# A change to a kernel

A Trainium2 kernel in raw Bass. Each change is traced through the code before it is run; then its result is given, and at the end why.

## The inputs

The reference program's inputs, by name, type and shape:

~~~text
L0_attn_x: float32 [4, 2048, 256]
L0_attn_w_qkv: float32 [768, 256]
L0_attn_w_out: float32 [256, 256]
L0_ffn_w_router: float32 [8, 256]
L0_ffn_w_gate: float32 [512, 256]
L0_ffn_w_down: float32 [8, 256, 512]
L0_c: float32 [4, 256]
L0_wmod: float32 [256, 1536]
~~~

## The kernel

This version passes the check below. Parts that the changes do not touch are left out, as marked.

~~~python
from contextlib import ExitStack
import concourse.bass as bass
from concourse import mybir
F32 = mybir.dt.float32
BF16 = mybir.dt.bfloat16
F32R = mybir.dt.float32r
I32 = mybir.dt.int32
ALU = mybir.AluOpType
ACT = mybir.ActivationFunctionType
AX_X = mybir.AxisListType.X
P = 128
D = 256
DC = D // P
H = 16
DH = D // H
HC = H // DC
VW = 32
SW = DH + 1
SPLIT = ((0, 0), (0, 1), (1, 0))
BATCH = 4
SEQ = 2048
TOK = BATCH * SEQ
TILES = TOK // P
GT = 4
GROUPS = TILES // GT
GW = GT * P
E = 8
F = 512
FC = F // P
CAP = 1280
SLOTS = E * CAP
ROW = D + 4 + D
BW = 256
BS = CAP // BW
BIG = 1.0e5
LN_EPS = 1e-5
DEN_EPS = 1e-6
NR = 29
def adaln_block(nc, x, wqkv, wo, wr, wg, wd, c, wmod, out, xe, mod_rows):
    with ExitStack() as ctx:
        def sb(name, shape, dt=F32):
            return ctx.enter_context(nc.sbuf_tensor(name, shape, dt))
        def ps(name):
            return ctx.enter_context(nc.psum_tensor(name, [P, 512], F32))
        def sem(name):
            return ctx.enter_context(nc.semaphore(name))
        X = sb("X", [P, TILES, D])
        QT = sb("QT", [P, 2, DC, GW])
        QM = sb("QM", [P, 2, 2, DC, P])
        KT = sb("KT", [P, 2, DC, GW])
        VA = sb("VA", [P, 2, GT, H, SW])
# ... lines 52 to 56 left out
        EX = sb("EX", [P, 2, GW])
# ... lines 58 to 63 left out
        w_qkv = sb("w_qkv", [P, 2, DC, 3 * D], F32R)
        w_o = sb("w_o", [P, DC, D])
        w_r = sb("w_r", [P, DC, 32])
        lgT = sb("lgT", [P, P])
        w_g = sb("w_g", [P, 2, DC, F], F32R)
        cT = sb("cT", [P, DC, BATCH])
        cS = sb("cS", [P, DC, BATCH])
        saca = sb("saca", [P, 2 * DC, BATCH])
        MB = sb("MB", [P, BATCH, 3, D])
        ident = sb("ident", [P, P])
        tri = sb("tri", [P, 2, P])
        before = sb("before", [P, P], BF16)
# ... lines 76 to 123 left out
        with ExitStack() as attention:
            Sm = attention.enter_context(nc.sbuf_tensor("Sm", [P, 2, H, P], F32))
        QS = sb("QS", [P, 2, FC, BW], F32R)
        KS = sb("KS", [P, 2, DC, BW], F32R)
        VS = sb("VS", [P, 2, DC, BW], F32R)
        w_d_lo = sb("w_d_lo", [P, FC, D], F32R)
        Smf = Sm[:].rearrange("p a h i -> p (a h i)")
        tmp, sgn = (KT[0:BATCH, 1, i, :].rearrange("p (k d) -> p k d", k=2) for i in range(2))
        wmod_sb = Smf[:, 0:DC * 6 * D].rearrange("p (a n) -> p a n", a=DC)
        KTf = KT[:].rearrange("p a c n -> p (a c n)")
        QTf = QT[:].rearrange("p a c n -> p (a c n)")
        EXf = EX[:].rearrange("p a n -> p (a n)")
        Hf = Hrow[:].rearrange("p a t r -> p (a t r)")
        w_qkv_raw = Hf[:, 0:DC * 3 * D].rearrange("p (c n) -> p c n", c=DC)
        mod12 = Hf[0:BATCH, 2048:2048 + 4 * D].rearrange("p (k d) -> p k d", k=4)
        w_g_raw = h2T[:]
        hT_raw = N1[:].rearrange("p t d -> p (t d)").rearrange("p (c n) -> p c n", c=DC)
        VAf = VA[:].rearrange("p a t h w -> p (a t h w)")
# ... lines 142 to 147 left out
        WD = [[wq_flat[:, k * 1024:(k + 1) * 1024].rearrange("p (f n) -> p f n", f=FC) for k in range(2)],
# ... lines 149 to 151 left out
        XT = [a.rearrange("p (k c n) -> p k c n", k=2, c=DC)
# ... lines 153 to 156 left out
        PJ = [ps("PJ0"), ps("PJ1")]
        SCW = ctx.enter_context(nc.psum_tensor("SCW", [P, 4, 512], F32))
        MA, MD, *SC = (SCW[:, k, :] for k in range(4))
        OB = ps("OB")
        SB = ps("SB")
        lg_ps = PJ[1][:, P:2 * P].rearrange("p (t w) -> p t w", t=GT)
        pos_ps = PJ[1][:, 0:GT * E].rearrange("p (t e) -> p t e", t=GT)
        x_in = [sem("x_in0"), sem("x_in1")]
        w_in = sem("w_in")
        wq_in = sem("wq_in")
        wm_in = [sem("wm_in_sa_ca"), sem("wm_in_rest")]
# ... lines 168 to 173 left out
        mod_mm = sem("mod_mm")
        mod_ev = sem("mod_ev")
        mb_ev = sem("mb_ev")
        gate_fix = sem("gate_fix")
        gb_in = [sem("gb_in0"), sem("gb_in1")]
        mb_in = sem("mb_in")
# ... lines 180 to 222 left out
        h2t_done = sem("h2t_done")
        wr_zero = sem("wr_zero")
        lgt_full = sem("lgt_full")
        lgt_done = sem("lgt_done")
# ... lines 227 to 232 left out
        rested = sem("rested")
        sent = [sem("sent0"), sem("sent1")]
        rows_in = [sem(f"rows_in{i}") for i in range(BS)]
        wd_in = [sem("wd_in0"), sem("wd_in1")]
        xt_full = sem("xt_full")
        xt_hi = sem("xt_hi")
        xt_lo = sem("xt_lo")
        wd_hi = sem("wd_hi")
        wd_lo = sem("wd_lo")
        gate_full = sem("gate_full")
        silu_done = sem("silu_done")
        hid_hi = sem("hid_hi")
        hid_lo = sem("hid_lo")
        y_full = sem("y_full")
        meta = sem("meta")
        ys_done = sem("ys_done")
        y_sent = [sem("y_sent0"), sem("y_sent1")]
        stored = sem("stored")
        N_CONST = 16
        block = ctx.enter_context(nc.Block())
        def at_least(eng, s, n):
            if not (isinstance(n, int) and n <= 0):
                eng.wait_ge(s, n)
        def run_slots(eng, slot, early=None):
            for it in (-1, 0, 1):
                for j in range(8):
                    slot(it, j, it * 8 + j)
                    if early and it == -1:
                        early(j)
            with eng.Fori(2, TILES // 8 - 1) as it:
                for j in range(8):
                    slot(it, j, 24 + j)
            for it in (TILES // 8 - 1, TILES // 8):
                for j in range(8):
                    slot(it, j, it * 8 + j)
            for j in range(2):
                slot(TILES // 8 + 1, j, TILES + 8 + j)
        def tile_ok(n):
            return 0 <= n < TILES
        def group_ok(n):
            return 0 <= n < GROUPS
        def halves(it, back):
            return (it - back) // 2 if isinstance(it, int) else (it - back) // 2
        def headslot(r):
            return [2 * r, 2 * r + 1]
        @block.sync
        def _(sp):
            xg = x.rearrange("(g t p) d -> g p t d", t=GT, p=P)
            sp.dma_start(X[:, 0:GT, :], xg[0]).then_inc(x_in[0], 16)
            sp.dma_start(wmod_sb[:, :, 2 * D:6 * D], wmod[:, :, 2 * D:6 * D]).then_inc(wm_in[1], 16)
            sp.dma_start(X[:, GT:2 * GT, :], xg[1]).then_inc(x_in[1], 16)
            sp.wait_ge(gate_fix, 5)
            sp.dma_start(mod_rows, mod12.rearrange("p k d -> p (k d)")).then_inc(mb_in, 16)
            sp.wait_ge(mb_in, 16)
            sp.dma_start(MB[:].rearrange("p b k d -> p b (k d)"),
                         mod_rows[:, 0:3 * D].unsqueeze(0).to_broadcast([P, BATCH, 3 * D])).then_inc(mb_in, 16)
            with sp.Fori(1, GROUPS // 2) as i:
                for k in range(2):
                    sp.wait_ge(x_in[k], i * 16)
                    sp.dma_start(X[:, bass.ds(i * (2 * GT) + k * GT, GT), :],
                                 x[bass.ds((i * 2 + k) * GW, GW), :].rearrange("(t p) d -> p t d", p=P)
                                 ).then_inc(x_in[k], 16)
            def leave(i, k):
                g = i * 2 + k
                sp.wait_ge(x1_done, g * GT + GT)
                sp.dma_start(out[bass.ds(g * GW, GW), :].rearrange("(t p) d -> p t d", p=P),
                             X[:, bass.ds(g * GT, GT), :]).then_inc(stored, 16)
                at_least(sp, sent[k], i * 128)
                sp.dma_start(Hrow[:, k, :, D + 4:ROW],
                             mod_rows[bass.ds(i // 2, 1), 3 * D:4 * D].unsqueeze(1).to_broadcast([P, GT, D])
                             ).then_inc(gb_in[k], 16)
            sp.wait_ge(w_lo, 1)
            for k in range(2):
                leave(0, k)
            with sp.Fori(1, GROUPS // 2) as i:
                for k in range(2):
                    leave(i, k)
            def load_wd(ep, k, n):
                if n >= 1:
                    sp.wait_ge(wd_hi, ep * 2 + k - 1)
                    sp.wait_ge(wd_lo, ep * 2 + k - 1)
                sp.dma_start(WD_raw[k].rearrange("p f n -> p (f n)"),
                             wd[bass.ds((ep * 2 + k) * P, P), :]).then_inc(wd_in[k], 16)
            sp.wait_ge(last_rows, 1)
            sp.wait_ge(h2t_done, 2 * GROUPS)
            load_wd(0, 0, 0)
            for k in range(2):
                sp.wait_ge(sent[k], 128 * (GROUPS // 2))
            sp.wait_ge(av_done, TILES)
            sp.wait_ge(route, NR * GROUPS)
            def load_rows(ep, s, n):
                S = ep * (2 * BS) + s
                if n >= BS:
                    sp.wait_ge(ys_done, 2 * (S - BS) + 2)
                sp.dma_start(Xr[s % BS],
                             xe[bass.ds(S * BW, BW), :].rearrange("(a p) r -> p a r", p=P)
                             ).then_inc(rows_in[s % BS], 16)
            def expert_pair(ep, n):
                for s in range(2 * BS):
                    if s % BS == 0 and not (n == 0 and s == 0):
                        load_wd(ep, s // BS, n)
                    load_rows(ep, s, 10 * n + s)
            expert_pair(0, 0)
            with sp.Fori(1, E // 2) as ep:
                expert_pair(ep, 1)
        @block.gpsimd
        def _(pool):
            pool.memset(w_r[:], 0.0).then_inc(wr_zero, 1)
            pool.memset(erow[:], 0.0).then_inc(fills, 1)
            pool.memset(ident[:], 1.0).then_inc(fills, 1)
# ... lines 343 to 379 left out
            def breather(k):
                pool.tensor_tensor(idle[:, k:k + 1], mhalf[:, 0:1], mhalf[:, 0:1], ALU.add).then_inc(breath, 1)
            def slot_(it, j, n):
                T = it * 8 + j
                G = it * 2 + j // 4
                gn, q, gp, tp = n // 4, j % 4, (j // 4) % 2, j % 2
                leaving = q < 2 and group_ok(gn - 3)
                if leaving and q == 0:
# ... lines 388 to 390 left out
                    pool.tensor_tensor(idle[:, 5:6], mhalf[:, 0:1], mhalf[:, 0:1], ALU.add).then_inc(rested, 1)
                    if gn - 3 == GROUPS - 1:
                        pool.wait_ge(last_rows, 1)
                    if gn == 3:
                        pool.wait_ge(init_out, 16)
                def modulate():
# ... lines 397 to 410 left out
                    for t in (2 * q - 4, 2 * q - 3):
                        pool.tensor_tensor(Hrow[:, hp, t, 0:D], Hrow[:, hp, t, 0:D],
                                           MB[:, bass.ds(b, 1), 1, :].rearrange("p a d -> p (a d)"),
                                           ALU.add).then_inc(h2_done, 1)
                if q == 3 and group_ok(gn - 1) and gn != GROUPS:
                    modulate()
                def send(t):
                    for k in range(2):
                        pool.indirect_dma_start(
                            xe, bass.IndirectOffsetOnAxis(sloti[:, 1 - gp, k, t:t + 1], 0), Hrow[:, 1 - gp, t, :], None,
                            bounds_check=SLOTS - 1, oob_is_err=False).then_inc(sent[1 - gp], 16)
                if leaving and gn != GROUPS:
                    send(2 * q)
                if q == 0 and group_ok(gn + 1) and gn >= 0:
# ... lines 425 to 428 left out
                def deviations(rs, vp, nm, nb, s_vp, s_pow, s_rstd, count):
                    pool.wait_ge(s_vp, count)
                    pool.tensor_tensor(rs[:], vp[:], mhalf[:], ALU.pow).then_inc(s_pow, 1)
                    pool.wait_ge(s_pow, count)
                    pool.tensor_tensor(nb[:], nm[:], rs[:], ALU.mult).then_inc(s_rstd, 1)
                if q == 2 and group_ok(gn - 1) and gn != GROUPS:
                    deviations(rs2, vp2, nm2, nb2, vpe2, pow2, rstd2, G)
                if q == 2 and group_ok(gn + 2):
                    deviations(rs1, vp1, nm1, nb1, vpe1, pow1, rstd1, G + 3)
                if tile_ok(n - 1):
                    pool.wait_ge(og_done, T)
                    xt = X[:, bass.ds(T - 1, 1), :].rearrange("p a d -> p (a d)")
                    pool.tensor_tensor(xt, xt, og[:], ALU.add).then_inc(x1_done, 1)
                if q == 1 and gn == GROUPS:
                    deviations(rs2, vp2, nm2, nb2, vpe2, pow2, rstd2, G)
                if q == 2 and group_ok(gn - 1) and gn != GROUPS:
                    modulate()
                if leaving and gn != GROUPS:
                    send(2 * q + 1)
                if leaving and q == 1 and gn == GROUPS:
                    for t in range(GT):
                        send(t)
            pool.wait_ge(consts, N_CONST)
            run_slots(pool, slot_)
            def down_lo(ep, k):
                pool.wait_ge(wd_hi, ep * 2 + k + 1)
                pool.tensor_tensor(WD[k][1], WD_raw[k], WD[k][0].bitcast(F32), ALU.subtract).then_inc(wd_lo, 1)
            def give_back(ep, s, n):
                S = ep * (2 * BS) + s
                if s % BS == 2 and not (n >= 100 and s >= BS):
                    down_lo(*((ep, 1) if s < BS else (ep + 1, 0)))
                if s % BS == 0 and n >= 1:
                    pool.wait_ge(y_sent[0], 32 * (ep * BS + (s + 1) // 2))
                    pool.wait_ge(y_sent[1], 32 * (ep * BS + s // 2))
                pool.wait_ge(breath, 4 * (GROUPS - 1) + S)
                pool.wait_ge(ys_done, 2 * S + 2)
                breather(4)
                for a in range(2):
                    pool.indirect_dma_start(
                        out, bass.IndirectOffsetOnAxis(desti[s % 2][:, a:a + 1], 0), Ys[s % 2][:, a, :], None,
                        bounds_check=TOK - 1, oob_is_err=False, compute_op=ALU.add).then_inc(y_sent[s % 2], 16)
            down_lo(0, 0)
            pool.wait_ge(stored, 16 * GROUPS)
            for s in range(2 * BS):
                give_back(0, s, s)
            with pool.Fori(1, E // 2 - 1) as ep:
                for s in range(2 * BS):
                    give_back(ep, s, 10)
            for s in range(2 * BS):
                give_back(E // 2 - 1, s, 100)
            for k in range(2):
                pool.wait_ge(y_sent[k], 32 * (E * BS // 2))
        @block.scalar
        def _(act):
            act.dma_start(cT[:], c).then_inc(c_in, 16)
            act.dma_start(wmod_sb[:, :, 0:2 * D], wmod[:, :, 0:2 * D]).then_inc(wm_in[0], 16)
            act.dma_start(w_qkv_raw, wqkv).then_inc(wq_in, 16)
            act.wait_ge(wr_zero, 1)
            for dst, src in ((w_o[:], wo), (w_r[:, :, 0:E], wr), (w_g_raw, wg)):
                act.dma_start(dst, src).then_inc(w_in, 16)
            act.wait_ge(c_in, 16)
            act.activation(cS[:], cT[:], ACT.Silu).then_inc(c_silu, 1)
            act.wait_ge(wq_in, 16)
            act.activation(w_qkv[:, 0], w_qkv_raw, ACT.Copy).then_inc(w_hi, 1)
            def early(j):
                if j == 3:
                    act.wait_ge(mod_mm, 1)
                    act.activation(saca[:, 0:DC, :], MA[:, 0:DC * BATCH].rearrange("p (a b) -> p a b", a=DC),
                                   ACT.Copy).then_inc(mod_ev, 1)
                    act.activation(saca[:, DC:2 * DC, :],
                                   MA[:, DC * BATCH:2 * DC * BATCH].rearrange("p (a b) -> p a b", a=DC),
                                   ACT.Copy, bias=1.0).then_inc(mod_ev, 1)
                    act.wait_ge(mod_ev, 2)
                if j == 4:
                    act.wait_ge(w_in, 48)
                    act.activation(w_g[:, 0], w_g_raw, ACT.Copy).then_inc(w_hi, 1)
                    act.wait_ge(consts, N_CONST)
                    act.dma_start(xe[:, 0:D + 4].rearrange("(p n) r -> p n r", p=P),
                                  erow[:].to_broadcast([P, SLOTS // P, D + 4])).then_inc(init_out, 16)
            def stage1_transposed(it, G, cidx, bcol):
                N = G + 1
                act.wait_ge(pj_full, 8 * N + 2)
                act.activation(hT_raw[:, cidx, :], PJ[cidx][:], ACT.Identity,
                               scale=saca[:, DC + cidx, bass.ds(bcol, 1)],
                               bias=saca[:, cidx, bass.ds(bcol, 1)]).then_inc(h_raw, 1)
            def stage1_hi(G, cidx):
                N = G + 1
                act.wait_ge(h_raw, 2 * N + cidx + 1)
                act.activation(hT[:, 0, cidx, :], hT_raw[:, cidx, :], ACT.Copy).then_inc(h_hi, 1)
            def stage1_qk(G, m, npar, n_next):
                N = G + 1
                act.wait_ge(pj_full, 8 * N + m + 3)
                if n_next >= 1 or m >= 2:
                    act.wait_ge(phi_done, 4 * N + m - 1)
                if n_next >= 2:
                    act.wait_ge(av_done, 4 * (N - 1))
                dst = QT if m < 2 else KT
                act.activation(EX[:, m % 2, :], PJ[m % 2][:], ACT.Exp)
                act.activation(dst[:, npar, m % 2, :], PJ[m % 2][:], ACT.Relu).then_inc(pj_read, 1)
            def normalise(dst, t, xt, rs, nb, s_ready):
                act.activation(dst, X[:, bass.ds(xt, 1), :].rearrange("p a d -> p (a d)"), ACT.Identity,
                               scale=rs[:, t:t + 1], bias=nb[:, t:t + 1]).then_inc(s_ready, 1)
            def ln2_norm(it, G, gn, gp):
                act.wait_ge(rstd2, G)
                if gn == GROUPS:
                    act.wait_ge(h_lo, 2 * GROUPS)
                elif gn >= 2:
                    act.wait_ge(h2_scaled, 4 * (G - 1))
                for t in range(GT):
                    normalise(N1[:, t, :] if gn == GROUPS else N2[:, t, :], t, (G - 1) * GT + t, rs2, nb2, n2_ready)
            def ln1_norm(G, gl):
                L = G + 2
                act.wait_ge(rstd1, L + 1)
                if gl >= 1:
                    act.wait_ge(h_lo, 2 * L)
                for t in range(GT):
                    normalise(N1[:, t, :], t, L * GT + t, rs1, nb1, n1_ready)
            def take(dst, src, s_full, G):
                act.wait_ge(s_full, G - 1)
                act.activation(dst[:], src, ACT.Copy).then_inc(taken, 1)
            def next_tile_queries(T, q, gp, tp, n):
                q1, g1 = (q + 1) % 4, (gp if q < 3 else 1 - gp)
                act.wait_ge(phi_done, (T + 1 - q1) + 4)
                if n >= 1:
                    act.wait_ge(sc_full[0], 2 * T)
                    act.wait_ge(sc_full[1], 2 * T)
                for odd in range(2):
                    act.activation(QM[:, 1 - tp, odd], QT[:, g1, :, q1 * P:(q1 + 1) * P], ACT.Copy,
                                   scale=parity[:, odd:odd + 1]).then_inc(q_masked, 1)
            def stage1_v(G, u, npar, n_next):
                N = G + 1
                act.wait_ge(pj_full, 8 * N + u + 7)
                if n_next >= 2:
                    act.wait_ge(av_done, 4 * (N - 1))
                act.activation(VA[:, npar, 2 * u:2 * u + 2, :, 0:DH],
                               PJ[u][:].rearrange("p (t h e) -> p t h e", t=2, h=H),
                               ACT.Copy).then_inc(pj_read, 1)
            def slot_(it, j, n):
                T = it * 8 + j
                G = it * 2 + j // 4
# ... lines 569 to 581 left out
                if q == 0 and group_ok(gn - 2):
                    for cidx in range(DC):
# ... lines 584 to 586 left out
                        act.activation(h2T[:, cidx, :], PJ[cidx][:], ACT.Copy).then_inc(h2t_done, 1)
                if q == 0 and gn == GROUPS + 1:
                    act.wait_ge(sent[gp], 128 * (GROUPS // 2 - 1))
                    act.activation(Hrow[:, gp, :, 0:D], N1[:], ACT.Copy).then_inc(last_rows, 1)
                if tile_ok(n):
# ... lines 592 to 594 left out
                if stage1:
                    if q == 0:
                        bcol = halves(it, 0) if gp == 0 else halves(it, -1)
                        if isinstance(bcol, int):
                            bcol = max(bcol, 0)
                        stage1_transposed(it, G, 0, bcol)
# ... lines 601 to 616 left out
                if tile_ok(n):
                    act.wait_ge(av_done, T + 1)
                    if n >= 1:
                        act.wait_ge(on_full, T)
                    act.activation(OTs[:].rearrange("p a i -> p (a i)"), OB[:], ACT.Copy).then_inc(ot_done, 1)
                if q == 2 and group_ok(gn - 1):
                    ln2_norm(it, G, gn, gp)
# ... lines 624 to 637 left out
            act.wait_ge(dve_setup, 2)
            run_slots(act, slot_, early)
            def hidden(ep, s, n):
                S = ep * (2 * BS) + s
                for hh in range(2):
                    act.wait_ge(gate_full, 2 * S + hh + 1)
                    if n >= 2:
                        act.wait_ge(hid_lo, 2 * (S - 2) + hh + 1)
                        act.wait_ge(y_full, S - 1)
                    f = slice(2 * hh, 2 * hh + 2)
                    act.activation(hid_raw[s % 2][:, f, :], SC[hh].rearrange("p (f n) -> p f n", f=2),
                                   ACT.Silu).then_inc(silu_done, 1)
                    act.wait_ge(silu_done, 2 * S + hh + 1)
                    act.activation(hid[s % 2][0][:, f, :], hid_raw[s % 2][:, f, :], ACT.Copy).then_inc(hid_hi, 1)
            def slots_hi(ep, s, n):
                S = ep * (2 * BS) + s
                act.wait_ge(xt_full, S + 1)
                if n >= 2:
                    act.wait_ge(gate_full, 2 * (S - 1))
                act.activation(XT[s % 2][:, 0].rearrange("p c n -> p (c n)"), PJ[s % 2][:],
                               ACT.Copy).then_inc(xt_hi, 1)
            def down_hi(ep, k, n):
                act.wait_ge(wd_in[k], 16 * (ep + 1))
                if n >= 1:
                    act.wait_ge(y_full, (ep * 2 + k - 1) * BS)
                act.activation(WD[k][0], WD_raw[k], ACT.Copy).then_inc(wd_hi, 1)
            def step_b(ep, s, n, last):
                if not (last and s >= 2 * BS - 2):
                    slots_hi(*((ep, s + 2) if s + 2 < 2 * BS else (ep + 1, s + 2 - 2 * BS)), n + 2)
                if not (last and s == 2 * BS - 1):
                    e1, s1 = (ep, s + 1) if s + 1 < 2 * BS else (ep + 1, 0)
                    hidden(e1, s1, n + 1)
                if s % BS == 1 and not (last and s >= BS):
                    down_hi(*((ep, 1, n // 10) if s < BS else (ep + 1, 0, 1)))
            down_hi(0, 0, 0)
            for s in range(2):
                slots_hi(0, s, s)
            hidden(0, 0, 0)
            for s in range(2 * BS):
                step_b(0, s, s, False)
            with act.Fori(1, E // 2 - 1) as ep:
                for s in range(2 * BS):
                    step_b(ep, s, 10, False)
            for s in range(2 * BS):
                step_b(E // 2 - 1, s, 10, True)
        @block.vector
        def _(dve):
            dve.memset(VA[:], 1.0).then_inc(dve_setup, 1)
            def early(j):
                if j == 0:
                    dve.wait_ge(consts, N_CONST)
                    dve.tensor_reduce(parity[:, 0:1], pairmask[:], AX_X, ALU.add).then_inc(gate_fix, 1)
                    dve.wait_ge(gate_fix, 1)
                    dve.tensor_scalar(parity[:, 1:2], parity[:, 0:1], -1.0, 1.0, ALU.mult, ALU.add).then_inc(dve_setup, 1)
                if j == 2:
                    dve.wait_ge(w_hi, 1)
                    dve.tensor_tensor(w_qkv[:, 1], w_qkv_raw, w_qkv[:, 0].bitcast(F32), ALU.subtract).then_inc(w_lo, 1)
                if j == 4:
                    for cidx in range(DC):
                        dve.wait_ge(h_hi, cidx + 1)
                        dve.tensor_tensor(hT[:, 1, cidx, :], hT_raw[:, cidx, :], hT[:, 0, cidx, :].bitcast(F32),
                                          ALU.subtract).then_inc(h_lo, 1)
                    dve.wait_ge(mod_mm, 3)
                    dve.tensor_copy(mod12[:, 0:2, :], OBm).then_inc(gate_fix, 1)
                    dve.tensor_scalar(mod12[:, 2, :], SBm[:, 0, :], 1.0, None, ALU.add)
                    dve.tensor_copy(mod12[:, 3, :], SBm[:, 1, :]).then_inc(gate_fix, 1)
                    dve.wait_ge(gate_fix, 3)
                    gate = mod12[:, 0:4:3, :]
                    dve.scalar_tensor_tensor(tmp, gate, -1.0, gate, ALU.mult, ALU.max)
                    dve.tensor_scalar(sgn, gate, 0.0, 2.0, ALU.is_ge, ALU.mult).then_inc(gate_fix, 1)
                    dve.wait_ge(gate_fix, 4)
                    dve.tensor_scalar(tmp, tmp, 0.25, None, ALU.max).then_inc(mb_ev, 1)
                    dve.wait_ge(mb_ev, 1)
                    dve.scalar_tensor_tensor(gate, sgn, -1.0, tmp, ALU.add, ALU.mult).then_inc(gate_fix, 1)
                if j == 7:
                    dve.wait_ge(gate_fix, 5)
                    dve.wait_ge(w_hi, 2)
                    dve.tensor_tensor(w_g[:, 1], w_g_raw, w_g[:, 0].bitcast(F32), ALU.subtract).then_inc(w_lo, 1)
            OBm, SBm = (a[0:BATCH, :].rearrange("p (k d) -> p k d", k=2) for a in (OB, SB))
            def masked_scores(T, pair, tp, n):
                dve.wait_ge(sc_full[pair], 2 * T + 2)
                if pair == 0 and n >= 2:
                    dve.wait_ge(av_done, T - 1)
                o = Sm[:, tp].rearrange("p (c f) i -> p c (f i)", c=DC)[:, :, 4 * pair * P:(4 * pair + 4) * P]
                dve.tensor_tensor(o.rearrange("p c (k w) -> p c k w", k=2),
                                  SCW[:, 2 * pair:2 * pair + 2, :].rearrange("p k (c w) -> p c k w", c=DC),
                                  tri[:].rearrange("p k i -> p (k i)").unsqueeze(1).unsqueeze(1)
                                  .to_broadcast([P, DC, 2, 2 * P]), ALU.mult).then_inc(sm_done, 1)
            def normalise_heads(T, between):
                on = MD.rearrange("p (h w) -> p h w", h=H)
                dve.wait_ge(on_full, T)
                dve.tensor_scalar(den[:].unsqueeze(2), on[:, :, DH:DH + 1], DEN_EPS, None, ALU.max).then_inc(den_done, 1)
                between()
                dve.wait_ge(den_done, T)
                dve.reciprocal(rden[:], den[:]).then_inc(rden_done, 1)
                between()
                dve.wait_ge(rden_done, T)
                at_least(dve, at_full, T - 1)
                dve.tensor_tensor(An[:], on[:, :, 0:DH], rden[:].unsqueeze(2).to_broadcast([P, H, DH]),
                                  ALU.mult).then_inc(an_done, 1)
            def state(it, T, j):
                keep_it = carry[:].rearrange("p a b -> p (a b)")[:, bass.ds(it, 1)] if j == 7 else 1.0
                dve.wait_ge(state_full, T + 1)
                dve.scalar_tensor_tensor(Sbd[:, :, 0:SW], SB[:, 0:H * SW].rearrange("p (h w) -> p h w", h=H),
                                         keep_it, headmask[:], ALU.mult, ALU.mult).then_inc(sbd_done, 1)
            def phi(G, m, npar):
                N = G + 1
                dst = (QT if m < 2 else KT)[:, npar, m % 2, :]
                dve.wait_ge(pj_read, 6 * N + m + 1)
                dve.scalar_tensor_tensor(dst, dst, 1.0, EX[:, m % 2, :], ALU.add, ALU.min).then_inc(phi_done, 1)
            def ln_tail(st, mv, vp, nm, s_ag, s_vp, count):
                for t in range(GT):
                    dve.bn_aggr(mv[:, t, :], st[:, t, :]).then_inc(s_ag, 1)
                dve.wait_ge(s_ag, 4 * count)
                dve.tensor_scalar(nm[:].unsqueeze(2), mv[:, :, 0:1], -1.0, None, ALU.mult)
                dve.tensor_scalar(vp[:].unsqueeze(2), mv[:, :, 1:2], LN_EPS, None, ALU.add).then_inc(s_vp, 1)
            def ln1_stats(it, G, gp):
                L = G + 2
                xi = it + 2 if not isinstance(it, int) else it + 2
                dve.wait_ge(x_in[gp], 16 * xi)
                for t in range(GT):
                    dve.bn_stats(st1[:, t, :], X[:, bass.ds(L * GT + t, 1), :].rearrange("p a d -> p (a d)")
                                 ).then_inc(bn1, 1)
            revb = rev[:].unsqueeze(1).to_broadcast([P, GT, E])
            def wide(a):
                return a.unsqueeze(2).to_broadcast([P, GT, E])
            def done(ins):
                ins.then_inc(route, 1)
# ... lines 766 to 833 left out
            def place_ids(it, pg):
                row = Hrow[:, pg].rearrange("p t r -> p r t")
                dve.tensor_scalar(row[:, D + 3:D + 4, :], rk[:, 0:1, :], -1.0, float(E), ALU.mult, ALU.add)
                dve.tensor_copy(row[:, D + 2:D + 3, :], tokf[:].unsqueeze(1))
            def slot_(it, j, n):
                T = it * 8 + j
                G = it * 2 + j // 4
# ... lines 841 to 844 left out
                small = [0]
                hold = [q == 1 and gn == GROUPS]
                def between():
                    if hold[0]:
                        return
                    k = small[0]
                    small[0] += 1
                    if group_ok(gn - 2):
                        if q == 1 and k < 8:
                            choose(G - 2, k)
                        if q == 2 and k < 5:
                            choose(G - 2, k + 8)
                        if q == 3 and k < 9:
                            place(it, G - 2, gp, gn, k)
# ... lines 859 to 863 left out
                if q == 3 and group_ok(gn - 2):
                    if gn == GROUPS + 1:
                        dve.wait_ge(last_rows, 1)
                    place_ids(it, gp)
# ... lines 868 to 871 left out
                between()
                if q == 2 and group_ok(gn - 1) and gn != GROUPS:
                    ln_tail(st2, mv2, vp2, nm2, ag2, vpe2, G)
                between()
# ... lines 876 to 891 left out
                if tile_ok(n - 2):
                    dve.wait_ge(x1_done, T - 1)
                    dve.bn_stats(st2[:, (j - 2) % 4, :], X[:, bass.ds(T - 2, 1), :].rearrange("p a d -> p (a d)")
                                 ).then_inc(bn2, 1)
                if q == 1 and gn == GROUPS:
                    hold[0] = False
                    dve.wait_ge(bn2, 4 * G)
                    ln_tail(st2, mv2, vp2, nm2, ag2, vpe2, G)
                if q == 1 and group_ok(gn - 1) and gn != GROUPS:
                    dve.wait_ge(bn2, 4 * G)
                if q == 0:
                    if group_ok(gn + 2):
                        ln1_stats(it, G, gp)
                if q == 1 and group_ok(gn + 2):
                    dve.wait_ge(bn1, 4 * (G + 3))
                if q == 2 and gn == GROUPS:
                    for t in range(GT):
                        row = N1[:, t, :]
                        dve.wait_ge(n2_ready, 4 * (G - 1) + t + 1)
                        dve.tensor_tensor(row, row, MB[:, BATCH - 1, 2, :], ALU.mult).then_inc(h2_scaled, 1)
                        dve.wait_ge(h2_scaled, 4 * (G - 1) + t + 1)
                        dve.tensor_tensor(row, row, MB[:, BATCH - 1, 1, :], ALU.add).then_inc(h2_done, 1)
                while small[0] < 13:
                    between()
                if q == 0 and group_ok(gn - 3):
                    dve.tensor_scalar(tokf[:], tokf[:], float(GW), None, ALU.add).then_inc(dve_setup, 1)
            run_slots(dve, slot_, early)
            def slots_lo(S, par):
                dve.wait_ge(xt_hi, S + 1)
                dve.tensor_tensor(XT[par][:, 1].rearrange("p c n -> p (c n)"), PJ[par][:],
                                  XT[par][:, 0].rearrange("p c n -> p (c n)").bitcast(F32),
                                  ALU.subtract).then_inc(xt_lo, 1)
            def hidden_lo(S, par):
                for hh in range(2):
                    f = slice(2 * hh, 2 * hh + 2)
                    dve.wait_ge(hid_hi, 2 * S + hh + 1)
                    dve.tensor_tensor(hid[par][1][:, f, :], hid_raw[par][:, f, :],
                                      hid[par][0][:, f, :].bitcast(F32), ALU.subtract).then_inc(hid_lo, 1)
# ... lines 930 to 947 left out
            def weighted_rows(ep, s):
                S, par = ep * (2 * BS) + s, s % 2
                dve.wait_ge(y_full, S + 1)
                dve.wait_ge(meta, 5 * S + 5)
                for a in range(2):
                    dve.scalar_tensor_tensor(Ys[par][:, a, :], (MA, MD)[par][:, a * D:(a + 1) * D],
                                             bs[par][:, 8 + a:9 + a], Xr[s % BS][:, a, D + 4:ROW],
                                             ALU.mult, ALU.mult).then_inc(ys_done, 1)
            def step_b(ep, s, n, last):
                if not (last and s + 2 >= 2 * BS):
                    slots_lo(ep * (2 * BS) + s + 2, s % 2)
                slot_meta(ep, s, n)
                if not (last and s + 1 >= 2 * BS):
                    hidden_lo(ep * (2 * BS) + s + 1, (s + 1) % 2)
                weighted_rows(ep, s)
            slots_lo(0, 0)
            slots_lo(1, 1)
            hidden_lo(0, 0)
            for s in range(2 * BS):
                step_b(0, s, s, False)
            with dve.Fori(1, E // 2 - 1) as ep:
                for s in range(2 * BS):
                    step_b(ep, s, 10, False)
            for s in range(2 * BS):
                step_b(E // 2 - 1, s, 10, True)
        @block.tensor
        def _(pe):
            mm = pe.matmul
            pe.wait_ge(c_silu, 1)
            pe.wait_ge(wm_in[0], 16)
            for m in range(2 * DC):
                for k in range(DC):
                    last = mm(MA[:, m * BATCH:(m + 1) * BATCH], wmod_sb[:, k, m * P:(m + 1) * P], cS[:, k, 0:BATCH],
                              start=(k == 0), stop=(k == DC - 1))
            last.then_inc(mod_mm, 1)
            pe.wait_ge(dve_setup, 2)
            pe.wait_ge(consts, N_CONST)
            def modulation(hh):
                if hh == 0:
                    pe.wait_ge(wm_in[1], 16)
                for k in range(DC):
                    last = mm((OB, SB)[hh][0:BATCH, :], cS[:, k, :], wmod_sb[:, k, (2 + 2 * hh) * D:(4 + 2 * hh) * D],
                              start=(k == 0), stop=(k == DC - 1))
                last.then_inc(mod_mm, 1)
            def early(j):
                if j == 4:
                    modulation(0)
                    modulation(1)
                if j == 7:
                    pe.wait_ge(w_in, 48)
            def scores(T, q, gp, tp):
                pe.wait_ge(q_masked, 2 * T + 2)
                at_least(pe, sm_done, 2 * T)
                at_least(pe, og_done, T - 1)
                at_least(pe, at_done, T - 1)
                for cc in range(DC):
                    for r in range(4):
                        rows = slice(32 * r, 32 * r + 32)
                        last = mm(SCW[:, r, cc * 2 * P:(cc + 1) * 2 * P], KT[rows, gp, cc, q * P:(q + 1) * P],
                                  QM[rows, tp, :, cc, :], start=True, stop=True)
                        if cc == DC - 1:
                            last.then_inc(sc_full[r // 2], 1)
            def head_rows(T, n):
                pe.wait_ge(ot_done, T)
                if tile_ok(n):
                    pe.wait_ge(sm_done, 2 * T + 1)
                else:
                    pe.wait_ge(og_done, T - 1)
                for i in range(4):
                    last = pe.transpose(MD[:, i * P:(i + 1) * P], OTs[:, i, :], ident[:])
                last.then_inc(on_full, 1)
            def key_rows(T, q, gp):
                pe.wait_ge(sm_done, 2 * T + 1)
                for cc in range(DC):
                    last = pe.transpose(MA[:, cc * P:(cc + 1) * P], KT[:, gp, cc, q * P:(q + 1) * P], ident[:])
                last.then_inc(knt_full, 1)
            def from_state(T, q, gp):
                at_least(pe, ot_done, T)
                at_least(pe, sbd_done, T)
                for i in range(4):
                    mm(OB[:, i * P:(i + 1) * P], Sbd[:, 4 * i:4 * i + 4, :].rearrange("p h w -> p (h w)"),
                       QT[:, gp, i // 2, q * P:(q + 1) * P], start=(i == 0), stop=False, skip_group_check=True)
            def from_tile(T, G, q, gp, tp, part):
                if q == 0 and part == 0:
                    pe.wait_ge(pj_read, 6 * G + 6)
                pe.wait_ge(sm_done, 2 * T + 1 + part)
                for i in (part, part + 2):
                    for a in range(4):
                        h = 4 * i + a
                        last = mm(OB[32 * a:32 * a + SW, i * P:(i + 1) * P], VA[:, gp, q, h, :], Sm[:, tp, h, :],
                                  start=False, stop=(part == 1), skip_group_check=True)
                if part == 1:
                    last.then_inc(av_done, 1)
            def add_to_state(T, q, gp, tp, j):
                pe.wait_ge(kn_done, T + 1)
                both = SB[:, 0:H * SW]
                if j == 0:
                    mm(both.rearrange("p (h w) -> p h w", h=H), ident[:], Sbd[:, :, 0:SW], start=True, stop=False,
                       skip_group_check=True)
                for cc in range(DC):
                    last = mm(SB[:, cc * HC * SW:(cc + 1) * HC * SW].rearrange("p (h w) -> p h w", h=HC),
                              Kn[:, tp, cc * P:(cc + 1) * P], VA[:, gp, q, cc * HC:(cc + 1) * HC, 0:SW],
                              start=False, stop=True, skip_group_check=True)
                last.then_inc(state_full, 1)
            def attention_columns(T, n):
                pe.wait_ge(an_done, T)
                if tile_ok(n):
                    pe.wait_ge(kn_done, T + 1)
                else:
                    pe.wait_ge(at_done, T - 1)
                a = An[:].rearrange("p h e -> p (h e)")
                for cc in range(DC):
                    last = pe.transpose(MA[:, cc * P:(cc + 1) * P], a[:, cc * P:(cc + 1) * P], ident[:])
                last.then_inc(at_full, 1)
            def out_product(T):
                pe.wait_ge(at_done, T)
                for cc in range(DC):
                    last = mm(MD[:, 0:D], ATs[:, cc, :], w_o[:, cc, :], start=(cc == 0), stop=(cc == DC - 1))
                last.then_inc(op_full, 1)
            def stage1_transposes(G, gn):
                N = G + 1
                pe.wait_ge(n1_ready, 4 * N + 4)
                at_least(pe, pj_read, 6 * N)
                if group_ok(gn - 2):
                    pe.wait_ge(h2t_done, 2 * (G - 2) + 2)
                for cc in range(DC):
                    for t in range(GT):
                        last = pe.transpose(PJ[cc][:, t * P:(t + 1) * P], N1[:, t, cc * P:(cc + 1) * P], ident[:])
                    last.then_inc(pj_full, 1)
            def stage1_qk(G, m):
                N = G + 1
                if isinstance(G, int) and N == 0 and m == 0:
                    pe.wait_ge(w_lo, 1)
                if m == 0:
# ... lines 1082 to 1085 left out
                for cc in range(DC):
                    for i, (hp, wp) in enumerate(SPLIT):
                        last = mm(PJ[m % 2][:], w_qkv[:, wp, cc, m * P:(m + 1) * P], hT[:, hp, cc, :],
                                  start=(cc + i == 0), stop=(cc == DC - 1 and i == len(SPLIT) - 1))
                last.then_inc(pj_full, 1)
            def stage1_v(G, u):
                N = G + 1
                pe.wait_ge(pj_read, 6 * N + 3 + u)
                for t in range(2):
                    for cc in range(DC):
                        for i, (hp, wp) in enumerate(SPLIT):
                            last = mm(PJ[u][:, t * D:(t + 1) * D],
                                      hT[:, hp, cc, (2 * u + t) * P:(2 * u + t + 1) * P],
                                      w_qkv[:, wp, cc, 2 * D:3 * D], start=(cc + i == 0),
                                      stop=(cc == DC - 1 and i == len(SPLIT) - 1))
                last.then_inc(pj_full, 1)
            def h2_transposes(G, gn, hp):
# ... lines 1103 to 1109 left out
                for cc in range(DC):
                    for t in range(GT):
                        row = N1[:, t, :] if gn == GROUPS + 1 else Hrow[:, hp, t, 0:D]
                        last = pe.transpose(PJ[cc][:, t * P:(t + 1) * P], row[:, cc * P:(cc + 1) * P], ident[:])
                    last.then_inc(h2t_full, 1)
            def logits(G, stage1):
                if stage1:
                    pe.wait_ge(h_raw, 2 * (G + 1) + 2)
                pe.wait_ge(h2t_done, 2 * (G - 2) + 2)
                for cc in range(DC):
                    for t in range(GT):
                        last = mm(PJ[1][32 * t:32 * t + 32, 0:P], w_r[:, cc, :], h2T[:, cc, t * P:(t + 1) * P],
                                  start=(cc == 0), stop=(cc == DC - 1), skip_group_check=True)
                last.then_inc(lgt_full, 1)
            def logit_rows(G):
                pe.wait_ge(lgt_done, G - 1)
                pe.transpose(PJ[1][:, P:2 * P], lgT[:], ident[:]).then_inc(lg_full, 1)
            def positions(G, T, n):
                g = G - 2
                pe.wait_ge(route, NR * g + 13)
                if group_ok(n // 4 + 1):
                    pe.wait_ge(pj_read, 6 * (G + 1) + 4)
                all_ = pos_ps
                mm(all_, before[:], mask[:], start=True, stop=True, skip_group_check=True)
                for t in range(GT - 1):
                    mm(all_[:, t + 1:GT, :], ones[:], mask[:, t:t + 1, :].to_broadcast([P, GT - 1 - t, E]),
                       start=False, stop=True, skip_group_check=True)
                mm(all_, ones[:], macc[:].unsqueeze(1).to_broadcast([P, GT, E]), start=False, stop=True,
                   skip_group_check=True).then_inc(pos_full, 1)
            def slot_(it, j, n):
                T = it * 8 + j
                G = it * 2 + j // 4
# ... lines 1142 to 1187 left out
                if q == 0 and group_ok(gn - 2):
                    logits(G, stage1)
            run_slots(pe, slot_, early)
            pe.wait_ge(route, NR * GROUPS)
            pe.wait_ge(w_lo, 2)
            def slot_columns(ep, s, n):
                S, par = ep * (2 * BS) + s, s % 2
                pe.wait_ge(rows_in[s % BS], 16 * (ep * 2 + s // BS + 1))
                if n >= 2:
                    pe.wait_ge(xt_lo, S - 1)
                for cc in range(DC):
                    for a in range(2):
                        last = pe.transpose(PJ[par][:, cc * BW + a * P:cc * BW + (a + 1) * P],
                                            Xr[s % BS][:, a, cc * P:(cc + 1) * P], ident[:])
                last.then_inc(xt_full, 1)
            def gate(ep, s, n):
                S, par = ep * (2 * BS) + s, s % 2
                pe.wait_ge(xt_lo, S + 1)
                for hh in range(2):
                    if n >= 1:
                        pe.wait_ge(silu_done, 2 * (S - 1) + hh + 1)
                    for f in (2 * hh, 2 * hh + 1):
                        for cc in range(DC):
                            for i, (wp, xp) in enumerate(SPLIT):
                                last = mm(SC[hh][:, (f % 2) * BW:(f % 2 + 1) * BW],
                                          w_g[:, wp, cc, f * P:(f + 1) * P], XT[par][:, xp, cc, :],
                                          start=(cc + i == 0), stop=(cc == DC - 1 and i == len(SPLIT) - 1))
                    last.then_inc(gate_full, 1)
            def down(ep, s, n):
# ... lines 1217 to 1222 left out
                for a in range(2):
                    for f in range(FC):
                        for i, (hp, wp) in enumerate(SPLIT):
                            last = mm((MA, MD)[par][:, a * D:(a + 1) * D], hid[par][hp][:, f, a * P:(a + 1) * P],
                                      WD[k][wp][:, f, :], start=(f + i == 0),
                                      stop=(f == FC - 1 and i == len(SPLIT) - 1))
                last.then_inc(y_full, 1)
            def step_b(ep, s, n, last):
                for ahead, part in ((2, slot_columns), (1, gate)):
                    if not (last and s + ahead >= 2 * BS):
                        part(*((ep, s + ahead) if s + ahead < 2 * BS else (ep + 1, s + ahead - 2 * BS)), n + ahead)
                down(ep, s, n)
# ... lines 1235 to 1244 left out
def kernel(L0_attn_x, L0_attn_w_qkv, L0_attn_w_out, L0_ffn_w_router, L0_ffn_w_gate, L0_ffn_w_down, L0_c, L0_wmod):
# ... lines 1246 to 1248 left out
    def chunked(a):
        a = np.asarray(a)
        return np.ascontiguousarray(a.reshape(DC, P, -1).transpose(1, 0, 2))
# ... lines 1252 to 1263 left out
    ins = [nc.dram_tensor(k, a.shape, F32, kind="ExternalInput").ap() for k, a in arrays.items()]
    out = nc.dram_tensor("out", (TOK, D), F32, kind="ExternalOutput").ap()
    xe = nc.dram_tensor("slot_rows", (SLOTS, ROW), F32, kind="Internal").ap()
    mod_rows = nc.dram_tensor("mod_rows", (BATCH, 4 * D), F32, kind="Internal").ap()
# ... lines 1268 to 1271 left out
~~~

## The check

Each version is built for the chip and then run in the instruction-level simulator with its race detector on. The run must end, and the outputs must be finite and agree with the reference within bounds. A version can fail by a data race, a semaphore race, a deadlock, NaN or inf, wrong values, a read of memory that it has not written, or a refusal by the build. The simulator fills memory that was never written with NaN and refuses most reads of bytes that still belong to an earlier tile.

## Change 1, to the kernel above

~~~diff
--- before.py
+++ after.py
@@ -257,8 +257,8 @@
             for it in (-1, 0, 1):
                 for j in range(8):
                     slot(it, j, it * 8 + j)
-                    if early and it == -1:
-                        early(j)
+                    if early and it <= 0:
+                        early(8 * it + 8 + j)
             with eng.Fori(2, TILES // 8 - 1) as it:
                 for j in range(8):
                     slot(it, j, 24 + j)
@@ -279,14 +279,21 @@
         def _(sp):
             xg = x.rearrange("(g t p) d -> g p t d", t=GT, p=P)
             sp.dma_start(X[:, 0:GT, :], xg[0]).then_inc(x_in[0], 16)
+            sp.wait_ge(x_in[0], 16)
             sp.dma_start(wmod_sb[:, :, 2 * D:6 * D], wmod[:, :, 2 * D:6 * D]).then_inc(wm_in[1], 16)
             sp.dma_start(X[:, GT:2 * GT, :], xg[1]).then_inc(x_in[1], 16)
+            sp.wait_ge(wr_zero, 1)
+            for dst, src in ((w_o[:], wo), (w_r[:, :, 0:E], wr), (w_g_raw, wg)):
+                sp.dma_start(dst, src).then_inc(w_in, 16)
             sp.wait_ge(gate_fix, 5)
             sp.dma_start(mod_rows, mod12.rearrange("p k d -> p (k d)")).then_inc(mb_in, 16)
+            for k in range(2):
+                sp.wait_ge(x_in[k], 16)
+                sp.dma_start(X[:, (2 + k) * GT:(3 + k) * GT, :], xg[2 + k]).then_inc(x_in[k], 16)
             sp.wait_ge(mb_in, 16)
             sp.dma_start(MB[:].rearrange("p b k d -> p b (k d)"),
                          mod_rows[:, 0:3 * D].unsqueeze(0).to_broadcast([P, BATCH, 3 * D])).then_inc(mb_in, 16)
-            with sp.Fori(1, GROUPS // 2) as i:
+            with sp.Fori(2, GROUPS // 2) as i:
                 for k in range(2):
                     sp.wait_ge(x_in[k], i * 16)
                     sp.dma_start(X[:, bass.ds(i * (2 * GT) + k * GT, GT), :],
@@ -483,9 +490,6 @@
             act.dma_start(cT[:], c).then_inc(c_in, 16)
             act.dma_start(wmod_sb[:, :, 0:2 * D], wmod[:, :, 0:2 * D]).then_inc(wm_in[0], 16)
             act.dma_start(w_qkv_raw, wqkv).then_inc(wq_in, 16)
-            act.wait_ge(wr_zero, 1)
-            for dst, src in ((w_o[:], wo), (w_r[:, :, 0:E], wr), (w_g_raw, wg)):
-                act.dma_start(dst, src).then_inc(w_in, 16)
             act.wait_ge(c_in, 16)
             act.activation(cS[:], cT[:], ACT.Silu).then_inc(c_silu, 1)
             act.wait_ge(wq_in, 16)
@@ -499,9 +503,10 @@
                                    MA[:, DC * BATCH:2 * DC * BATCH].rearrange("p (a b) -> p a b", a=DC),
                                    ACT.Copy, bias=1.0).then_inc(mod_ev, 1)
                     act.wait_ge(mod_ev, 2)
-                if j == 4:
+                if j == 9:
                     act.wait_ge(w_in, 48)
                     act.activation(w_g[:, 0], w_g_raw, ACT.Copy).then_inc(w_hi, 1)
+                if j == 11:
                     act.wait_ge(consts, N_CONST)
                     act.dma_start(xe[:, 0:D + 4].rearrange("(p n) r -> p n r", p=P),
                                   erow[:].to_broadcast([P, SLOTS // P, D + 4])).then_inc(init_out, 16)
@@ -697,6 +702,7 @@
                         dve.wait_ge(h_hi, cidx + 1)
                         dve.tensor_tensor(hT[:, 1, cidx, :], hT_raw[:, cidx, :], hT[:, 0, cidx, :].bitcast(F32),
                                           ALU.subtract).then_inc(h_lo, 1)
+                if j == 7:
                     dve.wait_ge(mod_mm, 3)
                     dve.tensor_copy(mod12[:, 0:2, :], OBm).then_inc(gate_fix, 1)
                     dve.tensor_scalar(mod12[:, 2, :], SBm[:, 0, :], 1.0, None, ALU.add)
@@ -709,11 +715,10 @@
                     dve.tensor_scalar(tmp, tmp, 0.25, None, ALU.max).then_inc(mb_ev, 1)
                     dve.wait_ge(mb_ev, 1)
                     dve.scalar_tensor_tensor(gate, sgn, -1.0, tmp, ALU.add, ALU.mult).then_inc(gate_fix, 1)
-                if j == 7:
-                    dve.wait_ge(gate_fix, 5)
+                if j == 10:
                     dve.wait_ge(w_hi, 2)
                     dve.tensor_tensor(w_g[:, 1], w_g_raw, w_g[:, 0].bitcast(F32), ALU.subtract).then_inc(w_lo, 1)
-            OBm, SBm = (a[0:BATCH, :].rearrange("p (k d) -> p k d", k=2) for a in (OB, SB))
+            OBm, SBm = (a[0:BATCH, :].rearrange("p (k d) -> p k d", k=2) for a in SC)
             def masked_scores(T, pair, tp, n):
                 dve.wait_ge(sc_full[pair], 2 * T + 2)
                 if pair == 0 and n >= 2:
@@ -986,16 +991,19 @@
                 if hh == 0:
                     pe.wait_ge(wm_in[1], 16)
                 for k in range(DC):
-                    last = mm((OB, SB)[hh][0:BATCH, :], cS[:, k, :], wmod_sb[:, k, (2 + 2 * hh) * D:(4 + 2 * hh) * D],
+                    last = mm(SC[hh][0:BATCH, :], cS[:, k, :], wmod_sb[:, k, (2 + 2 * hh) * D:(4 + 2 * hh) * D],
                               start=(k == 0), stop=(k == DC - 1))
                 last.then_inc(mod_mm, 1)
             def early(j):
                 if j == 4:
                     modulation(0)
+                if j == 6:
                     modulation(1)
                 if j == 7:
                     pe.wait_ge(w_in, 48)
             def scores(T, q, gp, tp):
+                if isinstance(T, int) and T == 0:
+                    pe.wait_ge(gate_fix, 3)
                 pe.wait_ge(q_masked, 2 * T + 2)
                 at_least(pe, sm_done, 2 * T)
                 at_least(pe, og_done, T - 1)
~~~

### Trace

1. Hunks in diff order.
- `run_slots`: `early` now runs for `it` -1 and 0, with index `8*it+8+j`, so 0..15.
- SP: a wait on `x_in[0]`; the `w_in` loads (w_o, w_r, w_g_raw) move here behind `wr_zero`; X groups 2 and 3 are loaded before the MB broadcast; the `Fori` starts at 2.
- ACT: the `w_in` loads are removed; the w_g high copy moves to index 9, the xe initialisation to index 11.
- DVE: the mod12/gate code moves from index 4 to 7; the w_g low part from 7 to 10, losing `wait_ge(gate_fix, 5)`; OBm/SBm now view SC.
- PE: `modulation` writes SC[0] and SC[1] (SCW banks 2 and 3), its second half at index 6; `scores` for T == 0 waits `gate_fix` 3.

2. `early` indices: it=-1 gives 0..7 and it=0 gives 8..15; the loop's it=1 gives none. Index 9 follows slot n=1, 10 follows n=2, 11 follows n=3. Each old index below 8 keeps its place. PE has no branch above 7, so nothing runs twice.

3. X loads. x_in[0] and x_in[1] each reach 16 from groups 0 and 1. After gate_fix 5, `sp.wait_ge(x_in[k], 16)` precedes each new load, which takes the semaphore to 32. The loop begins at i=2 with wait 32 and loads groups 4 and 5; at i=7 it waits 112 and loads 14 and 15. All 16 groups load once. DVE `ln1_stats` waits 16 at it=-1 and 32 at it=0. Only one load per semaphore is in flight, so 16 cannot be made of partial counts from two DMAs, the danger the Trainium skill's DMA page describes.

4. Can SP and DVE block each other over those loads? SP waits gate_fix 5, raised by DVE in early(7), after slot n=-1. DVE first wants x_in[0] at 32 in slot n=0, after early(7). In it=-1 it wants only 16, and both of those loads are issued before SP's gate_fix wait. No cycle here.

5. `w_in`. SP waits `wr_zero`, raised by Pool's first instruction, so the memset of w_r precedes the partial load. Three increments give 48; PE waits 48 at early(7), ACT at early(9). The removed ACT block carried only the `wr_zero` wait, which moved with it. ACT has no other use of w_r in the printed lines.

6. w_g_raw is h2T. Is it overwritten before the delayed conversion? ACT first copies into h2T when `group_ok(gn - 2)`, n=8. DVE's subtract is at early(10), after n=2. ACT at n=6 runs `act.wait_ge(rstd2, G)` with G=1; rstd2 comes from Pool after `vpe2` 1, from DVE's `ln_tail` in slot n=6, later in the DVE stream than the subtract. So ACT's n=8 write is ordered after it. ACT's own read at early(9) raises the w_hi 2 that DVE's subtract waits for, so the same chain covers it.

7. w_hi and w_lo. ACT raises w_hi 1 early and 2 at early(9); DVE waits 2 at early(10). w_lo reaches 2 after n=2; PE waits it only after its slots, SP only for 1. DVE waiting after n=2 for ACT's n=1 work follows program progress.

8. xe initialisation at n=3. Pool waits `init_out` 16 when gn == 3, n=12, before its sends, and `consts` is waited before the DMA reads erow. erow's declaration is among lines left out. ACT reaches n=3 without anything Pool does at n=12.

9. Modulation in SC. Output [4, 512] fp32 fills exactly one 2 KiB bank; operands are as before. mod_mm goes 1, 2, 3; DVE waits 3 before reading. Bank 0 (MA) is read by ACT at early(3), a different bank. `SC` holds two APs, so the unpacking gives two views, and slicing an AP is what MA already receives. Each DVE copy has one PSUM input and an SBUF output.

10. Does `scores(0)` overwrite banks 2 and 3 under the DVE reads? It waits gate_fix 3. Count: parity gives 1, the first copy 2, the last copy 3; the uncounted `tensor_scalar` on SBm stands between the two copies. DVE is strict FIFO, so the last increment follows all three reads. `T` is a Python int for it=0, so the wait is emitted.

11. Could that new wait deadlock? PE's slot_ is partly left out; `next_tile_queries` for tile 0 runs at n=-1 and `scores(T)` wants `q_masked` 2T+2, so tile 0 is scored around n=0. q_masked 2 already requires phi_done 4, hence all PE work feeding phi of group 0. DVE then needs mod_mm 3, issued by PE at early(6). masked_scores for tile 0 cannot precede its sc_full. No printed line makes DVE wait for `scores(0)` before early(7).

12. wmod_sb lies in Sm, columns 0..3071. The delayed modulation(1) reads it; `masked_scores` writes Sm after `sc_full` 2, which PE raises after modulation in program order, and matmuls complete in order. Closed by that wait.

13. tmp and sgn are KT[0:4, 1, ...], now written after n=-1. ACT writes KT parity 1 for group 1 (N=1), m=2 and 3. `act.wait_ge(phi_done, 4 * N + m - 1)` asks 5 and 6: phi(0, m=0) and phi(0, m=1), placed on DVE in slots n>=0, after early(7). Parity 0 is the one filled in the prologue. The reuse is ordered.

14. mod12 occupies Hf 2048..3071; w_qkv_raw ends at 1536. SP sends mod12 after gate_fix 5 and waits mb_in 16 before the MB load and before `leave` touches Hrow. Waits in Pool's modulate are partly left out, unchanged. The dropped gate_fix 5 wait on DVE guarded an operation on w_g, which shares no bytes with gate, tmp or sgn.

15. OB and SB lose their first writer. Do they need it? `from_state` starts with start=(i==0) over all 128 partitions, then covers all 512 columns with clear bits overwriting. `add_to_state` at j=0 starts over columns 0..271, and `state` reads only those. No stale or unwritten column is read.

16. Weighing: no fault was found. The riskiest access is the scores of tile 0 into SCW banks 2 and 3 after the moved reads, closed by `pe.wait_ge(gate_fix, 3)`; next is KT parity 1, closed by the phi_done wait. The residue is the unseen slot order. The forecast is that the version passes.

Verdict before the run: it passes the check (chance of passing: 86 in 100).

### Result

The version passed the check. It also gave the right result on a Trainium2 chip.

## Why change 1 passed

A near version failed with a data race:

~~~text
PsumBankConflict: PSUM bank conflict (core 0): PE WRITE(OB) and the earlier DVE READ(OB) both use PSUM bank 6, partitions 0-31, and nothing orders them: the earlier instruction is DVE instruction #31 and engine PE is only synchronized with DVE instructions through #30.
Prior Instruction I-3367 : DVE TensorCopy wait:S[mod_mm]>=3 out=[dt.float32@Hrow_set+2048:[[4128, 4], [1, 512]]] in=[dt.float32@OB_set:[[512, 4], [1, 512]]]  update:S[gate_fix]++1
[cut]
~~~

From that version to this one:

~~~diff
--- before.py
+++ after.py
@@ -719,5 +719,5 @@
                     dve.wait_ge(w_hi, 2)
                     dve.tensor_tensor(w_g[:, 1], w_g_raw, w_g[:, 0].bitcast(F32), ALU.subtract).then_inc(w_lo, 1)
-            OBm, SBm = (a[0:BATCH, :].rearrange("p (k d) -> p k d", k=2) for a in (OB, SB))
+            OBm, SBm = (a[0:BATCH, :].rearrange("p (k d) -> p k d", k=2) for a in SC)
             def masked_scores(T, pair, tp, n):
                 dve.wait_ge(sc_full[pair], 2 * T + 2)
@@ -992,5 +992,5 @@
                     pe.wait_ge(wm_in[1], 16)
                 for k in range(DC):
-                    last = mm((OB, SB)[hh][0:BATCH, :], cS[:, k, :], wmod_sb[:, k, (2 + 2 * hh) * D:(4 + 2 * hh) * D],
+                    last = mm(SC[hh][0:BATCH, :], cS[:, k, :], wmod_sb[:, k, (2 + 2 * hh) * D:(4 + 2 * hh) * D],
                               start=(k == 0), stop=(k == DC - 1))
                 last.then_inc(mod_mm, 1)
@@ -1003,4 +1003,6 @@
                     pe.wait_ge(w_in, 48)
             def scores(T, q, gp, tp):
+                if isinstance(T, int) and T == 0:
+                    pe.wait_ge(gate_fix, 3)
                 pe.wait_ge(q_masked, 2 * T + 2)
                 at_least(pe, sm_done, 2 * T)
~~~

The easiest place to break is the DVE evacuation of the modulation result, moved from `early(4)` to `j == 7`. PE reaches tile 0 soon after, and `from_state` for T=0 meets `at_least(pe, ot_done, T)` and `at_least(pe, sbd_done, T)` with 0, so neither wait is emitted.

The near version kept `(OB, SB)`. Its message names that pair: PE's write of OB against DVE's `TensorCopy` from OB (#31), with PE synchronized only through #30. The PE order came likely through `q_masked`, which stands on `phi_done` 4; that lies before the moved copy. In the earlier kernel the copy sat at `j == 4`, likely ahead of the last phi, so the same chain covered it (phi's calls are left out).

This version puts the result in `SC`, so OB has no DVE reader. The next printed writer of those banks is `scores(0)`, now behind `pe.wait_ge(gate_fix, 3)`. The count is parity 1, first copy 2, last copy 3; the uncounted `tensor_scalar` lies between the copies in a strict FIFO. So all three reads precede the write. The rule comes from the message and the Trainium skill's PSUM page: PE and DVE accesses to one bank and quadrant must be ordered.

The trace in hindsight. The forecast was right. Step 10 decided it: it asked whether `scores(0)` overwrites the banks under the moved reads, counted `gate_fix` to 3 and placed the uncounted read. Step 15 showed that OB and SB need no earlier writer. Recounts agree: `x_in` waits run 32 to 112 for i=2 to 7, wmod_sb takes columns 0..3071, and mod12 takes 2048..3071.

Steps 11 and 13 rested partly on left-out `slot_` lines: where `scores(0)` is called, and the placing of phi "in slots n>=0". The pass settles both doubts for this build: no deadlock, and no race on KT parity 1. What the wait alone would do with OB kept is not run.

To carry over. When a PSUM read is moved later in one engine's stream, recheck whether the next writer of that bank on another engine still waits, directly or through a chain, for the read's own increment or that of a later compute instruction or drain of the reading engine; an old indirect chain may now end just before it. Count the semaphore up to the last read, uncounted reads included.
